# A change to a kernel

A Trainium2 kernel in raw Bass. Each change is traced through the code before it is run; then its result is given, and at the end why.

## The inputs

From the reference program:

~~~python
kernel_name = 'mk_dlrm_tower_d1_rec_r8_418a2e'
~~~

The reference program's inputs, by name, type and shape:

~~~text
dense_ctx: float32 [2048, 16]
ids: int32 [2048, 32]
tbl_0: float32 [1000, 16]
tbl_1: float32 [125000, 16]
tbl_2: float32 [12500, 16]
tbl_3: float32 [1000, 16]
tbl_4: float32 [1000, 16]
tbl_5: float32 [1250, 16]
tbl_6: float32 [125000, 16]
tbl_7: float32 [125000, 16]
tbl_8: float32 [12500, 16]
tbl_9: float32 [1000, 16]
tbl_10: float32 [125000, 16]
tbl_11: float32 [12500, 16]
tbl_12: float32 [1250, 16]
tbl_13: float32 [12500, 16]
tbl_14: float32 [1250, 16]
tbl_15: float32 [125000, 16]
tbl_16: float32 [1250, 16]
tbl_17: float32 [12500, 16]
tbl_18: float32 [1000, 16]
tbl_19: float32 [1250, 16]
tbl_20: float32 [1000, 16]
tbl_21: float32 [1000, 16]
tbl_22: float32 [12500, 16]
tbl_23: float32 [125000, 16]
tbl_24: float32 [12500, 16]
tbl_25: float32 [12500, 16]
tbl_26: float32 [125000, 16]
tbl_27: float32 [1000, 16]
tbl_28: float32 [12500, 16]
tbl_29: float32 [1250, 16]
tbl_30: float32 [1000, 16]
tbl_31: float32 [1250, 16]
W_top1: float32 [208, 512]
b_top1: float32 [512]
W_top2: float32 [512, 256]
b_top2: float32 [256]
W_top3: float32 [256, 1]
L0_rec_W0: float32 [32, 32, 64]
L0_rec_W1: float32 [32, 64, 64]
L0_rec_W2: float32 [32, 64, 64]
~~~

## The kernel

This version passes the check below.

~~~python
from contextlib import ExitStack
import concourse.bass as bass
from concourse import mybir
import numpy as np
ALU = mybir.AluOpType
ACT = mybir.ActivationFunctionType
AX_X = mybir.AxisListType.X
F32 = mybir.dt.float32
I32 = mybir.dt.int32
P = 128
FIELDS = 32
DIM = 16
K = 64
BATCH = 2048
Q = P // FIELDS
SB = 64
STEPS = BATCH // SB
COLS = SB * DIM
BLK = COLS // 2
XI = COLS // Q // DIM
TILES = BATCH // P
C0 = 5
CP = C0 - 1
CL = FIELDS * K // P
NT = CL // 2
NA = CP
POOL_CHUNK = NT - 1
CD = CL - 1
RING = 10
SP_QUADS, ACT_QUADS = (0, 1), (2, 3)
ALL_QUADS = 0, 2, 1, 3
H1, H2 = 512, 256
DENSE = 16
TOP = K + DENSE
GROUPS_L1 = [(0, 3), (3, 2), (5, 2), (8, 3), (11, 3), (14, 2)]
GROUPS_L2 = [(0, 2), (2, 3), (5, 2), (8, 3), (11, 1), (12, 2), (14, 2)]
GROUPS_LAST = [(0, 2), (2, 3), (5, 2), (8, 3), (11, 1), (12, 2), (14, 1), (15, 1)]
A_USED = CD - (NT - NA)
POOL_AFTER_L1, POOL_AFTER_L2 = 9, 11
POOL_AFTER_L1_OF_0, POOL_AFTER_L2_OF_0 = 1, 14
L0_AFTER = 3
L0_OF_1_AFTER = 10, 13
L0_OF_2_AFTER = 7
DVE_L0_OF_2_BEFORE = 2
GATHERED_BEFORE, THEN = 44, 4
LAST_GROUP = TILES // 2
MLP_AFTER = 5
BUSY_BETWEEN, BUSY_BEHIND = 2, 4
BUSY_AT_END = 2, 1
LAST_PAIR_AFTER = {1: 0, 9: 1}, {4: 2, 12: 3}
def mlp_part_of_turn(s):
    group, part = divmod(s - 4, 4)
    return (group, part) if s >= 4 and (group, part) != (0, 3) else None
def mlp_before(group):
    return 3 + 4 * (group - 1) if group > 0 else 0
def mlp_until(s):
    group, part = divmod(max(0, s - 4), 4)
    return 0 if s < 4 else 3 if (group, part) == (0, 3) else mlp_before(group) + part + 1
def tiles_of(group):
    return slice(max(0, 2 * group - 1), min(2 * group + 1, TILES))
def z_cols(t):
    return slice((t + 1) % 2 * P, ((t + 1) % 2 + 1) * P)
def gathers_before(s):
    return min(GATHERED_BEFORE + XI * s, XI * STEPS)
def sums_by_act(s):
    return s >= 4
def stored(s):
    return 32 * (s + 2)
def l0_by_dve(s):
    return min(2 * CP * (s + 1), 5 * CP)
def l0_by_pool(s):
    return CP * (s - 1) - CP // 2
def of_block(x, b):
    return x.rearrange("p (h b n) -> p b h n", h=2, b=2)[:, b]
def halves(acc):
    return acc.rearrange("p (h n) -> p h n", h=2)
def dve_slot(c):
    return c if c < POOL_CHUNK else c - 1
def dve_from(s, layer):
    if layer == 1:
        return max(0, 2 * CD * s - CD)
    return min(2 * CD * (s + 1), 2 * CD * STEPS - CD)
def pool_from(s, layer):
    if layer == 1:
        return max(0, 2 * s - 1)
    return min(2 * s + 2, 2 * STEPS - 1)
def build_kernel(nc, ids, table, first_row, dense_t, w0_mh, w0_hm, w1, w2, w_top1, b_top1, w_top2,
                 b_top2, w_top3, scratch, y):
    with ExitStack() as ctx:
        def sb(name, shape, dt=F32):
            return ctx.enter_context(nc.sbuf_tensor(name, shape, dt))
        def psum(name, shape, dt=F32):
            return ctx.enter_context(nc.psum_tensor(name, shape, dt))
        def sem(name):
            return ctx.enter_context(nc.semaphore(name))
        ids_s = sb("ids_s", [P, STEPS * XI], I32)
        first_s = sb("first_s", [P, 1], I32)
        x_rows = sb("x_rows", [P, 2, XI * DIM])
        spread = sb("spread", [P, 3, NT, COLS])
        q_tile = sb("q_tile", [P, COLS])
        p_dve = sb("p_dve", [P, RING, COLS])
        p_pool = sb("p_pool", [P, COLS])
        x_s = sb("x_s", [P, 2, COLS])
        p_l0 = sb("p_l0", [P, C0, COLS])
        out_l = sb("out_l", [P, 3, BLK])
        z = sb("z", [P, 2, 3, 2, SB // 2])
        z_all = sb("z_all", [P, 2, 2 * P])
        h1 = sb("h1", [P, H1 // P, 2 * P])
        h2 = h1[:, 0:H2 // P, :]
        y_row = h1[0:1, H2 // P, :]
        w0_b = sb("w0_b", [P, CP, K])
        w0_s = sb("w0_s", [P, C0, K])
        w1_s = sb("w1_s", [P, CL, K])
        w2_s = sb("w2_s", [P, CL, K])
        wt1 = sb("wt1", [P, 2, H1])
        wt2 = sb("wt2", [P, H1 // P, H2])
        small = sb("small", [P, (H1 + 2 * H2) // P])
        bt1, bt2, wt3 = small[:, 0:H1 // P], small[:, H1 // P:(H1 + H2) // P], small[:, (H1 + H2) // P:]
        acc0 = psum("acc0", [P, BLK])
        acc1 = [psum(f"acc1_{u}", [P, BLK]) for u in range(2)]
        acc2 = psum("acc2", [P, BLK])
        xa = psum("xa", [P, COLS])
        xb = psum("xb", [P, COLS])
        ids_loaded = sem("ids_loaded")
        ids_rest_loaded = sem("ids_rest_loaded")
        w_loaded = sem("w_loaded")
        ids_ready = sem("ids_ready")
        w0_ready = sem("w0_ready")
        gathered = [sem(f"gathered{u}") for u in range(2)]
        x_stored = sem("x_stored")
        half_stored_by_act = sem("half_stored_by_act")
        q_loaded = sem("q_loaded")
        half_gathered = [[sem(f"half{b}_of_step{s}_gathered") for b in range(2)] for s in range(2)]
        half_q_loaded = [[sem(f"half{b}_of_step{s}_q_loaded") for b in range(2)] for s in range(2)]
        half_a_loaded = [[sem(f"half{b}_of_step{s}_a_loaded") for b in range(2)] for s in range(2)]
        a_loaded = [sem(f"a_loaded{u}") for u in range(3)]
        b_loaded = [sem(f"b_loaded{u}") for u in range(3)]
        l0_made = sem("l0_made")
        l0_made_by_dve = sem("l0_made_by_dve")
        squares_made = sem("squares_made")
        l0_used = sem("l0_used")
        dve_made = sem("dve_made")
        dve_used = sem("dve_used")
        pool_made = sem("pool_made")
        pool_used = sem("pool_used")
        x1s_ready = sem("x1s_ready")
        x2s_ready = sem("x2s_ready")
        x1a_ready = sem("x1a_ready")
        x1b_ready = sem("x1b_ready")
        x2a_ready = sem("x2a_ready")
        x2b_ready = sem("x2b_ready")
        out_ready = [sem(f"out{n}_ready") for n in range(3)]
        z_made = [sem(f"z{n}_made") for n in range(3)]
        z_moved = sem("z_moved")
        dense_loaded = sem("dense_loaded")
        mlp_made = sem("mlp_made")
        mlp_done = sem("mlp_done")
        y_stored = sem("y_stored")
        CONSTS = [
            (w0_s[:], w0_mh.rearrange("(c p) k -> p c k", p=P)),
            (w0_b[:], w0_hm.rearrange("(c p) k -> p c k", p=P)),
            (w1_s[:], w1.rearrange("(c p) k -> p c k", p=P)),
            (w2_s[:], w2.rearrange("(c p) k -> p c k", p=P)),
            (wt2[:], w_top2.rearrange("(c p) n -> p c n", p=P)),
            (wt3, w_top3), (bt1, b_top1), (bt2, b_top2),
            (wt1[:, 0, :], w_top1[0:P]), (wt1[0:TOP, 1, :], w_top1[P:]),
        ]
        LOADED = 16 * len(CONSTS)
        FIRST_IDS = 2 * XI
        block = ctx.enter_context(nc.Block())
        def store_half_by(engine, s, b, signal):
            engine.wait_ge(half_gathered[s][b], 16 * XI // 2)
            n = XI // 2 * DIM
            for first in 0, FIELDS:
                dst = scratch[s, first:first + FIELDS, b * BLK:(b + 1) * BLK].rearrange(
                    "m (j n) -> m j n", j=Q)
                engine.dma_start(dst, x_rows[:, s, b * n:(b + 1) * n]).then_inc(signal, 16)
        def load_tiles_by(engine, s, first_tile, n, quads, signal):
            for q in quads:
                o = Q * first_tile + q + 1
                first = scratch[s, o:o + 1, :]
                src = bass.AP(first.tensor, first.offset, [[COLS, FIELDS], [Q * COLS, n], [1, COLS]])
                engine.dma_start(spread[q * FIELDS:(q + 1) * FIELDS, s % 3, first_tile:first_tile + n, :],
                                 src).then_inc(signal, 16)
        def load_half_by(engine, s, b, quads):
            cols = slice(b * BLK, (b + 1) * BLK)
            for q in quads:
                engine.dma_start(q_tile[q * FIELDS:(q + 1) * FIELDS, cols],
                                 scratch[s, 0:FIELDS, cols]).then_inc(half_q_loaded[s][b], 16)
            for i, n, signal in ((0, NA, half_a_loaded[s][0]),) if b == 0 else \
                    ((0, NA // 2, half_a_loaded[s][1]), (NA // 2, NA - NA // 2, a_loaded[s])):
                for q in quads:
                    o = Q * i + q + 1
                    first = scratch[s, o:o + 1, cols]
                    src = bass.AP(first.tensor, first.offset, [[COLS, FIELDS], [Q * COLS, n], [1, BLK]])
                    engine.dma_start(spread[q * FIELDS:(q + 1) * FIELDS, s, i:i + n, cols],
                                     src).then_inc(signal, 16)
        @block.sync
        def _(sp):
            def store_x(s):
                sp.wait_ge(gathered[s % 2], 16 * XI * (s // 2))
                for first in 0, FIELDS:
                    dst = scratch[s, first:first + FIELDS, :].rearrange("m (j n) -> (m j) n", j=Q)
                    sp.dma_start(dst, x_rows[:, s % 2, :]).then_inc(x_stored, 16)
            def load_half(s, b, quads):
                load_half_by(sp, s, b, quads)
            def load_a(s):
                if s >= 3:
                    sp.wait_ge(dve_made, dve_from(s - 3, 2) + A_USED)
                sp.wait_ge(x_stored, stored(s))
                load_tiles_by(sp, s, 0, NA, ALL_QUADS, a_loaded[s % 3])
            def load_b(s, quads):
                if s >= 3:
                    sp.wait_ge(dve_made, dve_from(s - 3, 2) + CD)
                    sp.wait_ge(pool_made, pool_from(s - 3, 2) + 1)
                load_tiles_by(sp, s, NA, NT - NA, quads, b_loaded[s % 3])
            def q_is_free(s):
                if s >= 1:
                    sp.wait_ge(l0_made_by_dve, l0_by_dve(s - 1))
                    sp.wait_ge(squares_made, 2 * s)
                if s >= 3:
                    sp.wait_ge(l0_made, l0_by_pool(s - 1))
            def load_q(s):
                q_is_free(s)
                for q in ALL_QUADS:
                    sp.dma_start(q_tile[q * FIELDS:(q + 1) * FIELDS, :],
                                 scratch[s, 0:FIELDS, :]).then_inc(q_loaded, 16)
            sp.dma_start(ids_s[:, 0:FIRST_IDS], ids[:, 0:FIRST_IDS]).then_inc(ids_loaded, 16)
            sp.dma_start(first_s[:], first_row).then_inc(ids_loaded, 16)
            sp.dma_start(ids_s[:, FIRST_IDS:], ids[:, FIRST_IDS:]).then_inc(ids_rest_loaded, 16)
            for dst, src in CONSTS:
                sp.dma_start(dst, src).then_inc(w_loaded, 16)
            for b in range(2):
                store_half_by(sp, 0, b, x_stored)
                sp.wait_ge(x_stored, 32 * (b + 1))
                load_half(0, b, SP_QUADS)
            load_b(0, SP_QUADS)
            store_half_by(sp, 1, 0, x_stored)
            sp.wait_ge(x_stored, 96)
            q_is_free(1)
            load_half(1, 0, ALL_QUADS)
            sp.wait_ge(half_stored_by_act, 32)
            load_half(1, 1, SP_QUADS)
            load_b(1, SP_QUADS)
            store_x(2)
            sp.wait_ge(x_stored, stored(2))
            load_q(2)
            load_a(2)
            for s in range(2, STEPS):
                load_b(s, ALL_QUADS)
                if s + 1 < STEPS:
                    store_x(s + 1)
                    load_a(s + 1)
                    load_q(s + 1)
        @block.gpsimd
        def _(pool):
            def gather(n):
                s, i = divmod(n, XI)
                if n == 0:
                    pool.wait_ge(ids_ready, 1)
                if n == FIRST_IDS:
                    pool.wait_ge(ids_ready, 2)
                if i == 0 and s >= 2:
                    pool.wait_ge(x_stored, stored(s - 2))
                if i == 0 and s == 3:
                    pool.wait_ge(half_stored_by_act, 32)
                nc.gpsimd.indirect_dma_start(
                    out=x_rows[:, s % 2, i * DIM:(i + 1) * DIM], out_offset=None, in_=table,
                    in_offset=bass.IndirectOffsetOnAxis(ap=ids_s[:, n:n + 1], axis=0),
                ).then_inc(half_gathered[s][i * 2 // XI] if s < 2 else gathered[s % 2], 16)
            def first_layer_products(s):
                pool.wait_ge(q_loaded, 16 * Q * (s - 1))
                pool.wait_ge(a_loaded[s % 3], 16 * Q * (s // 3 + 1))
                pool.wait_ge(l0_used, 2 * s)
                if s == 2:
                    pool.wait_ge(l0_made_by_dve, l0_by_dve(2))
                q = q_tile[:].rearrange("p (o n) -> p o n", o=1).broadcast_to([P, 2, COLS])
                for c in (0, 2) if s > 2 else (2,):
                    nc.gpsimd.tensor_tensor(p_l0[:, c:c + 2, :], spread[:, s % 3, c:c + 2, :],
                                            q, ALU.mult).then_inc(l0_made, 2)
            def product(s, layer):
                n = pool_from(s, layer)
                pool.wait_ge(x1s_ready if layer == 1 else x2s_ready, s + 1)
                if layer == 1:
                    pool.wait_ge(b_loaded[s % 3], 16 * Q * (s // 3 + 1))
                if n > 0:
                    pool.wait_ge(pool_used, n)
                nc.gpsimd.tensor_tensor(p_pool[:], spread[:, s % 3, POOL_CHUNK, :], x_s[:, layer - 1, :],
                                        ALU.mult).then_inc(pool_made, 1)
            def gathers(first, end):
                for n in range(min(first, XI * STEPS), min(end, XI * STEPS)):
                    gather(n)
            gathers(0, 3 * XI)
            product(0, 1)
            gathers(3 * XI, 3 * XI + THEN)
            product(1, 1)
            gathers(3 * XI + THEN, gathers_before(1) + THEN)
            for s in range(1, STEPS):
                n = gathers_before(s)
                if s + 1 < STEPS:
                    first_layer_products(s + 1)
                if s > 1:
                    gathers(n, n + THEN)
                product(s - 1, 2)
                gathers(n + THEN, n + 2 * THEN if s > 1 else n + 3 * THEN)
                if s + 1 < STEPS:
                    product(s + 1, 1)
                gathers(n + 2 * THEN if s > 1 else n + 3 * THEN, n + XI)
            product(STEPS - 1, 2)
        @block.scalar
        def _(act):
            def relu_a(acc, signal):
                for b in range(2):
                    for to in 0, K:
                        last = nc.scalar.activation(of_block(xa[to:to + K, :], b),
                                                    halves(acc[b * K:(b + 1) * K, :]), ACT.Relu)
                last.then_inc(signal, 1)
            def relu_b(acc, signal):
                for b in range(2):
                    lo, hi = acc[b * K:b * K + FIELDS, :], acc[b * K + FIELDS:(b + 1) * K, :]
                    for q in range(Q):
                        last = nc.scalar.activation(of_block(xb[q * FIELDS:(q + 1) * FIELDS, :], b),
                                                    halves(hi if q % 2 == 0 else lo), ACT.Relu)
                last.then_inc(signal, 1)
            def relu_s(acc, layer, signal):
                for b in range(2):
                    for to in 0, K:
                        last = nc.scalar.activation(of_block(x_s[to:to + K, layer - 1, :], b),
                                                    halves(acc[b * K:(b + 1) * K, :]), ACT.Relu)
                last.then_inc(signal, 1)
            def squares(s):
                act.wait_ge(q_loaded, 16 * Q * (s - 1))
                act.wait_ge(l0_used, 2 * s)
                nc.scalar.activation(p_l0[:, CP, :], q_tile[:], ACT.Square).then_inc(squares_made, 2)
            def half_squares(s, b):
                act.wait_ge(half_q_loaded[s][b], 16 * Q)
                if s > 0:
                    act.wait_ge(l0_used, 2 * s)
                cols = slice(b * BLK, (b + 1) * BLK)
                nc.scalar.activation(p_l0[:, CP, cols], q_tile[:, cols], ACT.Square).then_inc(squares_made, 1)
            def x1_a(s):
                if s == 1:
                    act.wait_ge(dve_made, POOL_CHUNK)
                if s >= 2:
                    act.wait_ge(dve_made, dve_from(s - 2, 2) + POOL_CHUNK)
                act.wait_ge(l0_used, 2 * (s + 1))
                relu_a(acc0, x1a_ready)
            def x1_s(s):
                if s > 0:
                    act.wait_ge(pool_made, pool_from(s - 1, 1) + 1)
                relu_s(acc0, 1, x1s_ready)
            def out_0(s):
                if s > 0:
                    act.wait_ge(z_made[0], s)
                nc.scalar.activation(out_l[:, 0, :], acc0[:], ACT.Relu).then_inc(out_ready[0], 1)
            def sums_0(s, part):
                act.wait_ge(out_ready[0], s + 1)
                if part == 0 and s % 2 == 0:
                    act.wait_ge(z_moved, s // 2 - 1)
                for i in range(part * SB // 4, (part + 1) * SB // 4):
                    cols = out_l[:, 0, i * DIM:(i + 1) * DIM]
                    last = nc.scalar.activation(cols, cols, ACT.Relu,
                                                accum_out=z[:, s // 2 % 2, 0, s % 2, i:i + 1])
                if part == 1:
                    last.then_inc(z_made[0], 1)
            def x1_b(s):
                if s == 1:
                    act.wait_ge(dve_made, CD)
                if s >= 2:
                    act.wait_ge(dve_made, dve_from(s - 2, 2) + CD)
                relu_b(acc0, x1b_ready)
            def x2_a(s):
                act.wait_ge(dve_used, dve_from(s, 1) + CD)
                if s == 0:
                    act.wait_ge(pool_used, 1)
                if s + 1 < STEPS:
                    act.wait_ge(dve_made, dve_from(s + 1, 1) + POOL_CHUNK)
                else:
                    act.wait_ge(dve_made, dve_from(s - 1, 2) + POOL_CHUNK)
                relu_a(acc1[s % 2], x2a_ready)
            def x2_b(s):
                if s + 1 < STEPS:
                    act.wait_ge(dve_made, dve_from(s + 1, 1) + CD)
                else:
                    act.wait_ge(dve_made, dve_from(s - 1, 2) + CD)
                relu_b(acc1[s % 2], x2b_ready)
            def x2_s(s):
                if s > 0:
                    act.wait_ge(pool_made, pool_from(s - 1, 2) + 1)
                relu_s(acc1[s % 2], 2, x2s_ready)
            def out_1(s):
                if s > 0:
                    act.wait_ge(z_made[1], s)
                nc.scalar.activation(out_l[:, 1, :], acc1[s % 2][:], ACT.Relu).then_inc(out_ready[1], 1)
            def out_2(s):
                act.wait_ge(dve_used, dve_from(s, 2) + CD)
                if s > 0:
                    act.wait_ge(z_made[2], s)
                nc.scalar.activation(out_l[:, 2, :], acc2[:], ACT.Relu).then_inc(out_ready[2], 1)
            def move_sums(t, to, k, n):
                to_cols = z_all[to:to + K, k, z_cols(t)].rearrange("p (u h b i) -> p b u h i",
                                                                  u=2, h=2, b=2)
                for b in range(2):
                    last = nc.scalar.activation(
                        to_cols[:, b], z[b * K:(b + 1) * K, t % 2, n].rearrange("p u (h i) -> p u h i", h=2),
                        ACT.Copy)
                return last
            def move_z01(t):
                act.wait_ge(z_made[0], 2 * (t + 1))
                move_sums(t, 0, 0, 0)
                act.wait_ge(z_made[1], 2 * (t + 1))
                move_sums(t, K, 0, 1)
            def move_z2(t):
                act.wait_ge(z_made[2], 2 * (t + 1))
                move_sums(t, 0, 1, 2).then_inc(z_moved, 1)
            def load_dense(group):
                tiles = tiles_of(group)
                first, last = z_cols(tiles.start), z_cols(tiles.stop - 1)
                act.dma_start(z_all[K:TOP, 1, first.start:last.stop],
                              dense_t[:, tiles.start * P:tiles.stop * P]).then_inc(dense_loaded, 16)
            def evict(group, part, h, chunks, bias, n_cols):
                act.wait_ge(mlp_made, mlp_before(group) + part + 1)
                for i, n in enumerate(chunks):
                    last = nc.scalar.activation(h[:, n, 0:n_cols], acc0[:, i * n_cols:(i + 1) * n_cols], ACT.Relu,
                                                bias=bias[:, n:n + 1])
                last.then_inc(mlp_done, 1)
            def store_y(group, part, n_cols):
                n = mlp_before(group) + part + 1
                act.wait_ge(mlp_made, n)
                nc.scalar.activation(y_row[:, 0:n_cols], acc0[0:1, 0:n_cols], ACT.Copy).then_inc(mlp_done, 1)
                act.wait_ge(mlp_done, n)
                tiles = tiles_of(group)
                act.dma_start(y[:, tiles.start * P:tiles.stop * P], y_row[:, 0:n_cols]).then_inc(y_stored, 16)
            def mlp_pair(group, part):
                if part == 0:
                    evict(group, 0, h1, (0, 1), bt1, 2 * P)
                elif part == 1:
                    act.wait_ge(y_stored, 16 * group)
                    evict(group, 1, h1, (2, 3), bt1, 2 * P)
                    load_dense(group + 1)
                elif part == 2:
                    evict(group, 2, h2, (0, 1), bt2, 2 * P)
                else:
                    store_y(group, 3, 2 * P)
            def mlp_single(group, part):
                if part == 0:
                    if group > 0:
                        act.wait_ge(y_stored, 16 * group)
                    evict(group, 0, h1, range(H1 // P), bt1, P)
                    if group < LAST_GROUP:
                        load_dense(group + 1)
                elif part == 1:
                    evict(group, 1, h2, range(H2 // P), bt2, P)
                else:
                    store_y(group, 2, P)
            load_dense(0)
            for b in range(2):
                act.wait_ge(x_stored, 32 * (b + 1))
                load_half_by(act, 0, b, ACT_QUADS)
                if b == 1:
                    load_tiles_by(act, 0, NA, NT - NA, ACT_QUADS, b_loaded[0])
                half_squares(0, b)
            act.wait_ge(w_loaded, LOADED)
            x1_a(0)
            x1_s(0)
            out_0(0)
            for s in range(STEPS):
                x1_b(s)
                if s >= 2:
                    out_2(s - 2)
                if s >= 1:
                    x2_a(s - 1)
                if sums_by_act(s):
                    sums_0(s, 0)
                if s == 0:
                    store_half_by(act, 1, 1, half_stored_by_act)
                    half_squares(1, 0)
                    act.wait_ge(half_stored_by_act, 32)
                    load_half_by(act, 1, 1, ACT_QUADS)
                    load_tiles_by(act, 1, NA, NT - NA, ACT_QUADS, b_loaded[1])
                    half_squares(1, 1)
                if s > 1 and s + 1 < STEPS:
                    squares(s + 1)
                if mlp_part_of_turn(s):
                    group, part = mlp_part_of_turn(s)
                    (mlp_pair if group > 0 else mlp_single)(group, part)
                if s == STEPS - 1:
                    move_z01(TILES - 2)
                    move_z2(TILES - 2)
                if s >= 1:
                    x2_b(s - 1)
                if s == STEPS - 1:
                    mlp_pair(LAST_GROUP - 1, 0)
                if s == 1:
                    squares(2)
                if s >= 1:
                    x2_s(s - 1)
                    out_1(s - 1)
                if sums_by_act(s) and s + 1 < STEPS:
                    sums_0(s, 1)
                if s % 2 == 1 and 3 <= s < STEPS - 1:
                    move_z01(s // 2 - 1)
                    move_z2(s // 2 - 1)
                if s + 1 < STEPS:
                    x1_a(s + 1)
                    x1_s(s + 1)
                    out_0(s + 1)
            x2_a(STEPS - 1)
            mlp_pair(LAST_GROUP - 1, 1)
            out_2(STEPS - 2)
            x2_b(STEPS - 1)
            x2_s(STEPS - 1)
            mlp_pair(LAST_GROUP - 1, 2)
            out_1(STEPS - 1)
            sums_0(STEPS - 1, 1)
            mlp_pair(LAST_GROUP - 1, 3)
            move_z01(TILES - 1)
            out_2(STEPS - 1)
            move_z2(TILES - 1)
            for part in range(3):
                mlp_single(LAST_GROUP, part)
            act.wait_ge(y_stored, 16 * (LAST_GROUP + 1))
        @block.vector
        def _(dve):
            def over(x, n):
                return x.rearrange("p (o n) -> p o n", o=1).broadcast_to([P, n, x.shape[1]])
            def products(s, layer, c, n):
                i = dve_from(s, layer) + dve_slot(c)
                if i + n > RING:
                    dve.wait_ge(dve_used, i + n - RING)
                to, tile = i % RING, c % NT
                x = xa if c < NT else xb
                nc.vector.tensor_tensor(p_dve[:, to:to + n, :], spread[:, s % 3, tile:tile + n, :],
                                        over(x[:], n), ALU.mult).then_inc(dve_made, n)
            def layer1(s, c, n):
                if c == 0:
                    dve.wait_ge(x1a_ready, s + 1)
                    dve.wait_ge(a_loaded[s % 3], 16 * Q * (s // 3 + 1))
                if c <= NA < c + n:
                    dve.wait_ge(b_loaded[s % 3], 16 * Q * (s // 3 + 1))
                if c == NT:
                    dve.wait_ge(x1b_ready, s + 1)
                products(s, 1, c, n)
            def layer2(s, c, n):
                if c == 0:
                    dve.wait_ge(x2a_ready, s + 1)
                if c == NT:
                    dve.wait_ge(x2b_ready, s + 1)
                products(s, 2, c, n)
            def sums(s, n):
                if s % 2 == 0 and s >= 4:
                    dve.wait_ge(z_moved, s // 2 - 1)
                dve.wait_ge(out_ready[n], s + 1)
                nc.vector.reduce_sum(z[:, s // 2 % 2, n, s % 2, :],
                                     out_l[:, n, :].rearrange("p (i d) -> p i d", d=DIM),
                                     AX_X).then_inc(z_made[n], 1)
            def first_layer_half(s, b, first, n):
                dve.wait_ge(half_q_loaded[s][b], 16 * Q)
                if b == 0:
                    dve.wait_ge(half_a_loaded[s][0], 16 * Q)
                elif first == 0:
                    dve.wait_ge(half_a_loaded[s][1], 16 * Q)
                else:
                    dve.wait_ge(a_loaded[s], 16 * Q)
                if s > 0:
                    dve.wait_ge(l0_used, 2 * s)
                cols = slice(b * BLK, (b + 1) * BLK)
                nc.vector.tensor_tensor(p_l0[:, first:first + n, cols], spread[:, s, first:first + n, cols],
                                        over(q_tile[:, cols], n), ALU.mult).then_inc(l0_made_by_dve, n)
            def first_layer_of_2():
                dve.wait_ge(q_loaded, 16 * Q)
                dve.wait_ge(a_loaded[2], 16 * Q)
                dve.wait_ge(l0_used, 4)
                n = CP // 2
                nc.vector.tensor_tensor(p_l0[:, 0:n, :], spread[:, 2, 0:n, :],
                                        over(q_tile[:], n), ALU.mult).then_inc(l0_made_by_dve, 2 * n)
            dve.wait_ge(ids_loaded, 32)
            nc.vector.tensor_tensor(ids_s[:, 0:FIRST_IDS], ids_s[:, 0:FIRST_IDS],
                                    first_s[:].broadcast_to([P, FIRST_IDS]), ALU.add).then_inc(ids_ready, 1)
            dve.wait_ge(ids_rest_loaded, 16)
            nc.vector.tensor_tensor(ids_s[:, FIRST_IDS:], ids_s[:, FIRST_IDS:],
                                    first_s[:].broadcast_to([P, STEPS * XI - FIRST_IDS]),
                                    ALU.add).then_inc(ids_ready, 1)
            dve.wait_ge(w_loaded, LOADED)
            for part in (w0_s[:, 0:CP - 1, :], w0_b[:, 0:CP - 1, :]), \
                    (w0_s[0:K, CP - 1, :], w0_b[0:K, CP - 1, :]), \
                    (w0_s[K:P - FIELDS, CP - 1, :], w0_b[K:P - FIELDS, CP - 1, :]):
                nc.vector.tensor_tensor(part[0], part[0], part[1], ALU.add).then_inc(w0_ready, 1)
            first_layer_half(0, 0, 0, CP)
            first_layer_half(0, 1, 0, CP // 2)
            first_layer_half(0, 1, CP // 2, CP // 2)
            for s in range(STEPS):
                for c, n in GROUPS_L1:
                    if c == NT:
                        if not sums_by_act(s):
                            sums(s, 0)
                        if s >= 2:
                            sums(s - 2, 1)
                    if s == 0 and c == L0_OF_1_AFTER[0] + 1:
                        first_layer_half(1, 0, 0, CP)
                    if s == 0 and c == L0_OF_1_AFTER[1] + 1:
                        first_layer_half(1, 1, 0, CP // 2)
                        first_layer_half(1, 1, CP // 2, CP // 2)
                    layer1(s, c, n)
                if s >= 2:
                    sums(s - 2, 2)
                if s >= 1:
                    for c, n in GROUPS_L2:
                        if s == 1 and c == DVE_L0_OF_2_BEFORE:
                            first_layer_of_2()
                        layer2(s - 1, c, n)
            for c, n in GROUPS_LAST:
                if c == NT:
                    sums(STEPS - 2, 1)
                    sums(STEPS - 2, 2)
                if c == CL - 2:
                    sums(STEPS - 1, 1)
                layer2(STEPS - 1, c, n)
            sums(STEPS - 1, 2)
        @block.tensor
        def _(pe):
            def contract(acc, w, prod, start, stop):
                for b in range(2):
                    last = nc.tensor.matmul(halves(acc[b * K:(b + 1) * K, :]), w, of_block(prod, b),
                                            start=start, stop=stop)
                return last
            def layer0(s, evictions):
                if evictions > 0:
                    pe.wait_ge(mlp_done, evictions)
                pe.wait_ge(x1b_ready, s)
                pe.wait_ge(out_ready[0], s)
                for c in CP, *range(CP):
                    if c == CP:
                        pe.wait_ge(squares_made, 2 * (s + 1))
                    elif s == 2 and c < CP // 2:
                        pe.wait_ge(l0_made_by_dve, l0_by_dve(2))
                    else:
                        pe.wait_ge(l0_made, l0_by_pool(s) - CP + c + 1)
                    last = contract(acc0, w0_s[:, c, :], p_l0[:, c, :], c == CP, c == CP - 1)
                last.then_inc(l0_used, 2)
            def layer0_half(s, h):
                if s > 0 and h == 0:
                    pe.wait_ge(x1b_ready, s)
                    pe.wait_ge(out_ready[0], s)
                for c in CP, *range(CP):
                    if c == CP:
                        pe.wait_ge(squares_made, 2 * s + h + 1)
                    else:
                        pe.wait_ge(l0_made_by_dve, 2 * CP * s + CP * h + c + 1)
                    for b in range(2):
                        last = nc.tensor.matmul(halves(acc0[b * K:(b + 1) * K, :])[:, h], w0_s[:, c, :],
                                                of_block(p_l0[:, c, :], b)[:, h],
                                                start=c == CP, stop=c == CP - 1)
                last.then_inc(l0_used, 1)
            def keep_busy(acc, n):
                for _ in range(n):
                    nc.tensor.matmul(acc[0:K, :], w1_s[:, 0, :],
                                     wt2[:, 0:BLK // H2, :].rearrange("p k n -> p (k n)"), start=True, stop=True)
            def pool_chunk(s, stop):
                pe.wait_ge(pool_made, pool_from(s, 1) + 1)
                contract(acc1[s % 2], w1_s[:, POOL_CHUNK, :], p_pool[:], False, stop
                         ).then_inc(pool_used, 1)
            def layer1(s, c):
                if c == 0 and s >= 2:
                    pe.wait_ge(out_ready[1], s - 1)
                if c != POOL_CHUNK:
                    i = dve_from(s, 1) + dve_slot(c)
                    pe.wait_ge(dve_made, i + 1)
                    contract(acc1[s % 2], w1_s[:, c, :], p_dve[:, i % RING, :], c == 0,
                             c == CL - 1 and s > 0).then_inc(dve_used, 1)
                if s == 1 and c == POOL_AFTER_L1_OF_0:
                    pool_chunk(0, True)
                if s > 0 and c == POOL_AFTER_L1:
                    pool_chunk(s, False)
            def layer2(s, c):
                if c == 0 and s > 0:
                    pe.wait_ge(out_ready[2], s)
                if c != POOL_CHUNK:
                    i = dve_from(s, 2) + dve_slot(c)
                    pe.wait_ge(dve_made, i + 1)
                    contract(acc2, w2_s[:, c, :], p_dve[:, i % RING, :], c == 0, c == CL - 1
                             ).then_inc(dve_used, 1)
                if c == (POOL_AFTER_L2 if s > 0 else POOL_AFTER_L2_OF_0):
                    pe.wait_ge(pool_made, pool_from(s, 2) + 1)
                    contract(acc2, w2_s[:, POOL_CHUNK, :], p_pool[:], False, False
                             ).then_inc(pool_used, 1)
            def acc0_is_free(step, evictions):
                pe.wait_ge(x1b_ready, step + 1)
                pe.wait_ge(out_ready[0], step + 1)
                if evictions > 0:
                    pe.wait_ge(mlp_done, evictions)
            def blocks(out, terms):
                for i, (w, x) in enumerate(terms):
                    for b in range(2):
                        last = nc.tensor.matmul(out[b * K:(b + 1) * K, :], w[:, b * K:(b + 1) * K], x,
                                                start=i == 0, stop=i == len(terms) - 1)
                return last
            def last_layer(n_cols):
                for k in range(H2 // P):
                    last = nc.tensor.matmul(acc0[0:1, 0:n_cols], wt3[:, k:k + 1], h2[:, k, 0:n_cols],
                                            start=(k == 0), stop=(k == H2 // P - 1))
                return last
            def z_is_there(group):
                pe.wait_ge(z_moved, tiles_of(group).stop)
                pe.wait_ge(dense_loaded, 16 * (group + 1))
            def mlp_pair(step, group, part):
                if part < 2:
                    z_is_there(group)
                acc0_is_free(step, mlp_before(group) + part)
                for n in range(2):
                    out = acc0[:, n * 2 * P:(n + 1) * 2 * P]
                    if part < 2:
                        cols = slice((2 * part + n) * P, (2 * part + n + 1) * P)
                        last = blocks(out, ((wt1[:, 0, cols], z_all[:, 0, :]),
                                            (wt1[0:TOP, 1, cols], z_all[0:TOP, 1, :])))
                    elif part == 2:
                        last = blocks(out, [(wt2[:, k, n * P:(n + 1) * P], h1[:, k, :])
                                            for k in range(H1 // P)])
                if part == 3:
                    last = last_layer(2 * P)
                last.then_inc(mlp_made, 1)
            def mlp_single(step, group, part):
                t = tiles_of(group).start
                if part == 0:
                    z_is_there(group)
                acc0_is_free(step, mlp_before(group) + part)
                if part == 0:
                    for n in range(H1 // P):
                        cols = slice(n * P, (n + 1) * P)
                        nc.tensor.matmul(acc0[:, cols], wt1[:, 0, cols], z_all[:, 0, z_cols(t)],
                                         start=True, stop=False)
                        last = nc.tensor.matmul(acc0[:, cols], wt1[0:TOP, 1, cols], z_all[0:TOP, 1, z_cols(t)],
                                                start=False, stop=True)
                elif part == 1:
                    for n in range(H2 // P):
                        cols = slice(n * P, (n + 1) * P)
                        for k in range(H1 // P):
                            last = nc.tensor.matmul(acc0[:, cols], wt2[:, k, cols], h1[:, k, 0:P],
                                                    start=(k == 0), stop=(k == H1 // P - 1))
                else:
                    last = last_layer(P)
                last.then_inc(mlp_made, 1)
            pe.wait_ge(w_loaded, LOADED)
            pe.wait_ge(w0_ready, 3)
            layer0_half(0, 0)
            keep_busy(acc2, BUSY_BETWEEN)
            layer0_half(0, 1)
            keep_busy(acc2, BUSY_BEHIND)
            for s in range(STEPS):
                for c in range(CL):
                    layer1(s, c)
                    if c == MLP_AFTER and mlp_part_of_turn(s):
                        group, part = mlp_part_of_turn(s)
                        (mlp_pair if group > 0 else mlp_single)(s, group, part)
                    if s == 0 and c in L0_OF_1_AFTER:
                        layer0_half(1, L0_OF_1_AFTER.index(c))
                if s > 0:
                    for c in range(CL):
                        layer2(s - 1, c)
                        if c == (L0_AFTER if s > 1 else L0_OF_2_AFTER) and s + 1 < STEPS:
                            layer0(s + 1, mlp_until(s))
                        if s + 1 == STEPS and c in LAST_PAIR_AFTER[0]:
                            mlp_pair(s, LAST_GROUP - 1, LAST_PAIR_AFTER[0][c])
            for c in range(CL):
                layer2(STEPS - 1, c)
                if c in LAST_PAIR_AFTER[1]:
                    mlp_pair(STEPS - 1, LAST_GROUP - 1, LAST_PAIR_AFTER[1][c])
            pe.wait_ge(out_ready[1], STEPS)
            keep_busy(acc1[0], BUSY_AT_END[0])
            mlp_single(STEPS - 1, LAST_GROUP, 0)
            keep_busy(acc1[0], BUSY_AT_END[1])
            mlp_single(STEPS - 1, LAST_GROUP, 1)
            mlp_single(STEPS - 1, LAST_GROUP, 2)
def pairs():
    delta, m = np.divmod(np.arange(CP * P), FIELDS)
    m = np.concatenate([m, np.arange(FIELDS)])
    return m, (m + np.concatenate([delta + 1, np.zeros(FIELDS, int)])) % FIELDS
def layer_rows():
    c, p = np.divmod(np.arange(CL * P), P)
    m = (p % FIELDS + Q * (c % NT) + p // FIELDS + 1) % FIELDS
    h = (p + FIELDS * (c // NT)) % K
    return m * K + h
def kernel(**inputs):
    import concourse.bacc as bacc
    from concourse.bass_utils import run_bass_kernel_spmd
    raw = {k: np.asarray(v) for k, v in inputs.items()}
    m, h = pairs()
    w0 = raw["L0_rec_W0"]
    w0_mh = np.zeros((C0 * P, K), np.float32)
    w0_mh[:len(m)] = w0[m, h]
    tables = [raw[f"tbl_{f}"] for f in range(FIELDS)]
    starts = np.cumsum([0] + [len(t) for t in tables[:-1]]).astype(np.int32)
    ids = raw["ids"].reshape(STEPS, Q, XI, FIELDS).transpose(3, 1, 0, 2).reshape(P, STEPS, XI)
    ids_of_halves = raw["ids"][:2 * SB].reshape(2, 2, Q, XI // 2, FIELDS).transpose(4, 2, 0, 1, 3)
    arrays = dict(
        ids=np.concatenate([ids_of_halves.reshape(P, 2, XI), ids[:, 2:]], axis=1).reshape(P, STEPS * XI),
        table=np.concatenate(tables), first_row=np.repeat(starts, Q)[:, None],
        dense_t=raw["dense_ctx"].T, w0_mh=w0_mh, w0_hm=w0[h, m][:CP * P],
        w1=raw["L0_rec_W1"].reshape(FIELDS * K, K)[layer_rows()],
        w2=raw["L0_rec_W2"].reshape(FIELDS * K, K)[layer_rows()],
        w_top1=raw["W_top1"], b_top1=raw["b_top1"].reshape(H1 // P, P).T,
        w_top2=raw["W_top2"], b_top2=raw["b_top2"].reshape(H2 // P, P).T,
        w_top3=raw["W_top3"].reshape(H2 // P, P).T,
    )
    arrays = {f"in_{k}": np.ascontiguousarray(v) for k, v in arrays.items()}
    nc = bacc.Bacc("TRN2", target_bir_lowering=False, num_devices=1)
    aps = {k[3:]: nc.dram_tensor(k, v.shape, mybir.dt.from_np(v.dtype), kind="ExternalInput").ap()
           for k, v in arrays.items()}
    y = nc.dram_tensor("y", (1, BATCH), F32, kind="ExternalOutput").ap()
    scratch = nc.dram_tensor("x0_of_steps", (STEPS, 2 * FIELDS, COLS), F32, kind="Internal").ap()
    build_kernel(nc, scratch=scratch, y=y, **aps)
    result = run_bass_kernel_spmd(nc, [arrays], core_ids=[0])
    return result.results[0]["y"].reshape(BATCH, 1)
~~~

## The check

Each version is built for the chip and then run in the instruction-level simulator with its race detector on. The run must end, and the outputs must be finite and agree with the reference within bounds. A version can fail by a data race, a semaphore race, a deadlock, NaN or inf, wrong values, a read of memory that it has not written, or a refusal by the build. The simulator fills memory that was never written with NaN and refuses most reads of bytes that still belong to an earlier tile.

## Change 1, to the kernel above

~~~diff
--- before.py
+++ after.py
@@ -64,6 +64,8 @@
     return min(GATHERED_BEFORE + XI * s, XI * STEPS)
 def sums_by_act(s):
     return s >= 4
+def copied(s, layer):
+    return s > 1 or layer == 2 and s > 0
 def stored(s):
     return 32 * (s + 2)
 def l0_by_dve(s):
@@ -328,6 +330,14 @@
                         last = nc.scalar.activation(of_block(x_s[to:to + K, layer - 1, :], b),
                                                     halves(acc[b * K:(b + 1) * K, :]), ACT.Relu)
                 last.then_inc(signal, 1)
+            def copy_a(layer):
+                return nc.scalar.activation(xa[:], x_s[:, layer - 1, :], ACT.Copy)
+            def copy_b(layer):
+                for q in range(Q):
+                    of = (q + 1) % Q * FIELDS
+                    last = nc.scalar.activation(xb[q * FIELDS:(q + 1) * FIELDS, :],
+                                                x_s[of:of + FIELDS, layer - 1, :], ACT.Copy)
+                return last
             def squares(s):
                 act.wait_ge(q_loaded, 16 * Q * (s - 1))
                 act.wait_ge(l0_used, 2 * s)
@@ -343,9 +353,14 @@
                     act.wait_ge(dve_made, POOL_CHUNK)
                 if s >= 2:
                     act.wait_ge(dve_made, dve_from(s - 2, 2) + POOL_CHUNK)
+                if copied(s, 1):
+                    act.wait_ge(x1s_ready, s + 1)
+                    copy_a(1).then_inc(x1a_ready, 1)
+                else:
+                    act.wait_ge(l0_used, 2 * (s + 1))
+                    relu_a(acc0, x1a_ready)
+            def x1_s(s):
                 act.wait_ge(l0_used, 2 * (s + 1))
-                relu_a(acc0, x1a_ready)
-            def x1_s(s):
                 if s > 0:
                     act.wait_ge(pool_made, pool_from(s - 1, 1) + 1)
                 relu_s(acc0, 1, x1s_ready)
@@ -368,23 +383,37 @@
                     act.wait_ge(dve_made, CD)
                 if s >= 2:
                     act.wait_ge(dve_made, dve_from(s - 2, 2) + CD)
-                relu_b(acc0, x1b_ready)
-            def x2_a(s):
+                if copied(s, 1):
+                    copy_b(1).then_inc(x1b_ready, 1)
+                else:
+                    relu_b(acc0, x1b_ready)
+            def layer1_is_done(s):
                 act.wait_ge(dve_used, dve_from(s, 1) + CD)
                 if s == 0:
                     act.wait_ge(pool_used, 1)
+            def x2_a(s):
+                if not copied(s, 2):
+                    layer1_is_done(s)
                 if s + 1 < STEPS:
                     act.wait_ge(dve_made, dve_from(s + 1, 1) + POOL_CHUNK)
                 else:
                     act.wait_ge(dve_made, dve_from(s - 1, 2) + POOL_CHUNK)
-                relu_a(acc1[s % 2], x2a_ready)
+                if copied(s, 2):
+                    act.wait_ge(x2s_ready, s + 1)
+                    copy_a(2).then_inc(x2a_ready, 1)
+                else:
+                    relu_a(acc1[s % 2], x2a_ready)
             def x2_b(s):
                 if s + 1 < STEPS:
                     act.wait_ge(dve_made, dve_from(s + 1, 1) + CD)
                 else:
                     act.wait_ge(dve_made, dve_from(s - 1, 2) + CD)
-                relu_b(acc1[s % 2], x2b_ready)
+                if copied(s, 2):
+                    copy_b(2).then_inc(x2b_ready, 1)
+                else:
+                    relu_b(acc1[s % 2], x2b_ready)
             def x2_s(s):
+                layer1_is_done(s)
                 if s > 0:
                     act.wait_ge(pool_made, pool_from(s - 1, 2) + 1)
                 relu_s(acc1[s % 2], 2, x2s_ready)
@@ -466,6 +495,8 @@
             out_0(0)
             for s in range(STEPS):
                 x1_b(s)
+                if s >= 1 and copied(s - 1, 2):
+                    x2_s(s - 1)
                 if s >= 2:
                     out_2(s - 2)
                 if s >= 1:
@@ -494,22 +525,27 @@
                 if s == 1:
                     squares(2)
                 if s >= 1:
-                    x2_s(s - 1)
+                    if not copied(s - 1, 2):
+                        x2_s(s - 1)
                     out_1(s - 1)
                 if sums_by_act(s) and s + 1 < STEPS:
                     sums_0(s, 1)
                 if s % 2 == 1 and 3 <= s < STEPS - 1:
                     move_z01(s // 2 - 1)
                     move_z2(s // 2 - 1)
-                if s + 1 < STEPS:
+                if s + 1 < STEPS and copied(s + 1, 1):
+                    x1_s(s + 1)
+                    out_0(s + 1)
+                    x1_a(s + 1)
+                elif s + 1 < STEPS:
                     x1_a(s + 1)
                     x1_s(s + 1)
                     out_0(s + 1)
+            x2_s(STEPS - 1)
             x2_a(STEPS - 1)
             mlp_pair(LAST_GROUP - 1, 1)
             out_2(STEPS - 2)
             x2_b(STEPS - 1)
-            x2_s(STEPS - 1)
             mlp_pair(LAST_GROUP - 1, 2)
             out_1(STEPS - 1)
             sums_0(STEPS - 1, 1)
@@ -624,11 +660,15 @@
                     last = nc.tensor.matmul(halves(acc[b * K:(b + 1) * K, :]), w, of_block(prod, b),
                                             start=start, stop=stop)
                 return last
+            def x1_is_read(s):
+                pe.wait_ge(x1s_ready, s + 1)
+                pe.wait_ge(out_ready[0], s + 1)
+                if not copied(s, 1):
+                    pe.wait_ge(x1b_ready, s + 1)
             def layer0(s, evictions):
                 if evictions > 0:
                     pe.wait_ge(mlp_done, evictions)
-                pe.wait_ge(x1b_ready, s)
-                pe.wait_ge(out_ready[0], s)
+                x1_is_read(s - 1)
                 for c in CP, *range(CP):
                     if c == CP:
                         pe.wait_ge(squares_made, 2 * (s + 1))
@@ -685,8 +725,7 @@
                     contract(acc2, w2_s[:, POOL_CHUNK, :], p_pool[:], False, False
                              ).then_inc(pool_used, 1)
             def acc0_is_free(step, evictions):
-                pe.wait_ge(x1b_ready, step + 1)
-                pe.wait_ge(out_ready[0], step + 1)
+                x1_is_read(step)
                 if evictions > 0:
                     pe.wait_ge(mlp_done, evictions)
             def blocks(out, terms):
~~~

### Trace

1. The diff in order.
 - `copied(s, layer)`: true for layer 1 from s=2, for layer 2 from s=1.
 - `copy_a`, `copy_b`: ACT fills PSUM `xa`, `xb` from SBUF `x_s`.
 - `x1_a`: the copied form waits on `x1s_ready`; `x1_s` gains the `l0_used` wait.
 - `x1_b`, `x2_a`, `x2_b`: copied forms; `layer1_is_done` is split out and called in `x2_s`.
 - ACT loop: `x2_s(s-1)` goes directly behind `x1_b(s)` from s=2; `x1_s`, `out_0`, `x1_a` is the new order for step 2 on; in the tail `x2_s(31)` goes ahead of `x2_a(31)`.
 - PE: `x1_is_read` replaces the `x1b_ready`/`out_ready[0]` pair in `layer0` and `acc0_is_free`.

2. Do the copies hold the same values? `relu_s` writes `x_s[to:to+K]` from `acc[b*K:(b+1)*K]` for `to in 0, K`, so quadrants 0..3 hold lo, hi, lo, hi. `relu_b` wants hi, lo, hi, lo. `of = (q + 1) % Q * FIELDS` gives quadrants 1, 2, 3, 0, which is hi, lo, hi, lo. Columns are already in `(h b n)` order in both, so a straight copy keeps them. Values agree.

3. Are the operands legal? `copy_a` writes [128, 1024] fp32, 4 KiB over two PSUM banks. The old `of_block(xa...)` output also had runs 512 columns apart in both banks. 4-byte writes by ScalarE to PSUM are allowed, and the Trainium skill gives a PSUM free limit of 4K. `copy_b` uses 32-partition spans starting at multiples of 32, with input and output quadrants that differ, as `relu_b` did.

4. RAW on ACT: `x1_a(2)` waits `x1s_ready` 3 before `copy_a`; `x1_s(2)` is issued earlier, so the wait can be met. `copy_b` follows on the same queue behind that wait. Layer 2 at s=1: turn 2 issues `x2_s(1)`, then `x2_a(1)` with `x2s_ready` 2, then `x2_b(1)`. `x2_s(0)` stays in its old place in turn 1, since `copied(0, 2)` is false. Each step therefore gets exactly one `x2_s`: 0 in turn 1, 1..30 at the heads of turns 2..31, 31 in the tail.

5. Is `acc0` still guarded? `layer0(2)` calls `x1_is_read(1)`: `x1s_ready` 2, `out_ready[0]` 2, and `x1b_ready` 2 because step 1 still uses `relu_b`. `layer0(3)` calls `x1_is_read(2)`: only `relu_s` and `out_0` read `acc0` for step 2, and both are waited for. The MLP starts at s=4, where the same two readers exist. `x1_s` now carries `act.wait_ge(l0_used, 2 * (s + 1))`, and `out_0` follows it. No bank of `acc0` is written during a read.

6. Is `acc1` still guarded? `x2_s(s)` calls `layer1_is_done(s)`, waiting `dve_used` to the last chunk of layer 1. For s>0 the pool chunk is issued at c=9, before that last matmul, and matmuls complete in program order. For s=0 `pool_used` 1 is kept. PE reuses the bank after `out_ready[1]`, whose `out_1` stands behind `x2_s`. Guarded.

7. `xa`, `xb` against DVE: the `dve_made` waits of `x1_a`, `x1_b`, `x2_a`, `x2_b` all remain. For example `x1_b(2)` still waits `dve_from(0, 2) + CD` = 45+15 = 60.

8. Can the earlier `x2_s(s-1)` deadlock? It waits `pool_made` for product (s-2, 2). For s=2 that is index 2, value 3. Pool reaches it after `first_layer_products(2)`, which needs `first_layer_of_2` in DVE turn 1, fed by `x2_a(0)`; `x2_s(0)`, issued in turn 1; and `pool_used` 2 from `pool_chunk(1)`. All precede ACT turn 2. In a middle turn, `out_2(s-2)`, formerly next, already needed all of layer 2 of s-2, whose PE stream contains the c=11 pool chunk. So the moved wait adds no dependence that was not met there.

9. The order `x1_s`, `out_0`, `x1_a`: `out_0(s+1)` waits `z_made[0]` s+1. For s=1 to 3, DVE does `sums(s, 0)` at c=8 of `layer1(s)`, before it needs `x1_a(s+1)`. From s=4 ACT issues `sums_0(s, 1)` ahead of it. `x1_s(s+1)` needs `layer0(s+1)`, issued after layer 2 chunk 3 of s-1 (chunk 7 for s=1), fed by `x2_a(s-1)`, already issued. No cycle.

10. The tail: `x2_s(31)` waits `pool_made` 62+1 = 63, product (30, 2), which needs `x2s_ready` 31 and `pool_used` 62 from `pool_chunk(31)`. PE's last pair, part 1 at c=9 of `layer2(30)`, needs the part 0 eviction, issued in turn 31. Nothing waited for stands behind `x2_s(31)`; it ends.

11. WAR on `x_s`, now also read by ACT. Pool reads are covered by the `pool_made` waits. For layer 1, is `copy_b(1)` of s over before `x1_s(s+1)`? `l0_used` comes from `layer0(s+1)`, issued after all of PE `layer1(s)`, whose c≥8 products waited `x1b_ready` s+1. Ordered by semaphores. For layer 2 in turn s, `x1_b(s)` first waits for all layer-2 products of s-2, hence `x2b_ready` s-1. Ordered as well.

12. The last trip differs. `x2_s(31)` writes `x_s[:, 1]` after `copy_b(2)` of step 30 read it. Its waits are layer 1 of step 31 and product (30, 2); neither implies `x2b_ready` 31. `mlp_pair(7, 0)` between them proves only that `copy_a` of step 30 is done, through PE chunk 1. So this one WAR rests on ACT alone. The Trainium skill states that ACT's queue is strict FIFO, and its measured same-engine hazards are reads after writes, not this kind. Several activations lie between: two evictions and `out_1(30)`. A streamed read by an earlier instruction precedes the write of a later one on that engine; the remaining doubt is how strictly the detector treats it.

13. Semaphore values: `x1s_ready` and `x2s_ready` have one producer, ACT, one increment per step; the new waiters use the same s+1 counts. `x1a_ready`, `x1b_ready`, `x2a_ready`, `x2b_ready` still rise once per step in either form. No wait can be met by another increment.

14. Weighing: values, PSUM guards and progress close. The riskiest access is the write of `x_s[:, 1]` by `x2_s(31)` behind `copy_b(2)` of step 30, closed by ACT's in-order queue rather than by a semaphore. The forecast is a pass, with a data race at that tail write as the main alternative.

Verdict before the run: it passes the check (chance of passing: 71 in 100).

### Result

The version failed with a data race.

~~~text
RaceCondition: Single-core race (core 0)
WRITE(x_s) without proper synchronization with prior op READ(x_s) which is Activation instruction #1767, but this WRITE is only synchronized with Activation instructions through #1766.
Prior Instruction I-5134 : ACT Activation wait:S[dve_made]>=930 out=[dt.float32@xb_set:[[1024, 32], [1, 1024]]] in=[dt.float32@x_s_set+66560:[[2048, 32], [1, 1024]], 0, 1, 0] func=ActivationFunctionType.Copy 
Current Instruction I-5145 : ACT Activation wait:S[pool_made]>=63 out=[dt.float32@x_s_set+1024:[[2048, 64], [512, 2], [1, 256]]] in=[dt.float32@acc1_1_set:[[512, 64], [1, 512]], 0, 1, 0] func=ActivationFunctionType.Relu 
~~~

## Trying a fix

Step 12 names this write. I-5134 is the first activation of `copy_b(2)` in `x2_b(30)` (930 = 915 + `CD`); I-5145 is `relu_s` in `x2_s(31)`, wait 63. Queue order does not satisfy the detector; `x2_s` needs `x2b_ready` at s.

~~~diff
--- before.py
+++ after.py
@@ -416,4 +416,5 @@
                 layer1_is_done(s)
                 if s > 0:
+                    act.wait_ge(x2b_ready, s)
                     act.wait_ge(pool_made, pool_from(s - 1, 2) + 1)
                 relu_s(acc1[s % 2], 2, x2s_ready)
~~~

`x2_b(s - 1)` is issued before `x2_s(s)` in every turn and in the tail, so the count s can be reached and no deadlock arises. The next increment of `x2b_ready` stands behind the wait on ACT. For step 31 the wait covers all four copies of step 30. `x1_s` already has this order through `l0_used`. The remaining risk is a later tail access that the first race hid; the `xa`, `xb` and `acc1` guards there hold. Chance of passing: 91 in 100.

The patched version passed the check.

The run confirms that the one wait in `x2_s` clears the reported race and that no later fault shows; it was not run on a chip. The patch cures the fault for the check. For steps 1 to 30 `x1_b` has already waited for as much; only `x2_s(31)` gains order by a semaphore, behind the copies of step 30 that already stood ahead of it in ACT's queue. The change stays whole.

## Why change 1 failed

The deciding rule comes from the message ("only synchronized with Activation instructions through #1766"): the detector wants an activation's write ordered by a wait or an explicit drain behind an earlier activation's read even on one engine. Before the change only Pool read `x_s`, and the `pool_made` waits of `x1_s` and `x2_s` covered that. The copies made ACT a reader too. In the middle turns `x1_b` covers layer 2; the tail has no such call.

On a chip the result is probably unharmed (not run): the Trainium skill's page on the tensor engine calls ACT strict FIFO, and two evictions and `out_1(30)` separate the last copy from the write.

On a chip. Only the checker objects to this; by the code and the pages no harm to the result on a chip follows (not run).

The trace in hindsight. Step 12 found the exact pair and that no semaphore covers it, then let it stand: "So this one WAR rests on ACT alone." The code itself argued for a wait: `sums_0` waits `out_ready[0]` for ACT's own `out_0`, `x1_a` waits `x1s_ready` for ACT's own `relu_s`, and `sums_0` also waits `z_moved` before it overwrites the sums that ACT's own `move_sums` read. Those show same-engine ordering being paid for by waits; the first two are reads after writes, the last is a write after reads.

Step 12 also understated one chain: "`mlp_pair(7, 0)` between them proves only that `copy_a` of step 30 is done". PE's `z_is_there(7)` waits for `z_moved` 15 too, so ACT is proved through `move_z2(14)`, still short of `copy_b`. Step 14 then ranked the queue order as closing the case. Step 11's account of the middle turns agrees with the code, and the patched version leaves them as they were apart from a wait that is already met. Step 7 miscounted its example: `dve_from(0, 2)` is 30, so `x1_b(2)` waits for 30 + 15 = 45, not 60; the conclusion that the `dve_made` waits remain still holds.

To carry over. When an engine becomes a new reader of a buffer that it also rewrites, find a semaphore chain or an explicit drain between the last read and the next write on every trip, the unrolled tail included; this detector does not take the ACT queue's order in their place.
